# A change to a kernel

A Trainium2 kernel in Tile. Each change is traced through the code before it is run; then its result is given, and at the end why.

## The inputs

From the reference program:

~~~python
kernel_name = 'mk_adj_resnorm_d1_adj_512_9267eb'
def setup_inputs(seed: int = 0):
    np.random.seed(seed)
    _w = jnp.asarray
    def _rec_inputs():
        import jax
        import jax.numpy as jnp
        _gk = jax.random.key(seed)
        x = -0.0002928 + 1 * jax.random.normal(jax.random.fold_in(_gk, 1), (16, 1024, 512), jnp.float32)
        _w = (1.0 + jnp.arange(1024, dtype=jnp.float32)) ** -0.5
        _w = _w / _w.mean()
        _pij = jnp.clip(0.00390625 * _w[:, None] * _w[None, :], 0.0, 1.0)
        _a = jax.random.uniform(jax.random.fold_in(_gk, 2), (1024, 1024)) < _pij
        _af = _a.astype(jnp.float32)
        adj = _af
        return x, adj
    x, adj = _rec_inputs()
    def _L0_gnn_setup():
        import jax, jax.numpy as jnp
        import numpy as np
        B, N, D, H = (4, 2048, 512, 8)
        HD = D // H
        key = jax.random.key(seed)
        ks = jax.random.split(key, 10)
        x = jax.random.normal(ks[0], (B, N, D), dtype=jnp.float32)
        adj = (jax.random.uniform(ks[1], (N, N)) < 0.1).astype(jnp.float32)
        s = 1.0 / np.sqrt(D)
        Wq = jax.random.normal(ks[2], (D, D), dtype=jnp.float32) * s
        Wk = jax.random.normal(ks[3], (D, D), dtype=jnp.float32) * s
        Wv = jax.random.normal(ks[4], (D, D), dtype=jnp.float32) * s
        Wo = jax.random.normal(ks[5], (D, D), dtype=jnp.float32) * s
        bq = jnp.zeros((D,), jnp.float32)
        bk = jnp.zeros((D,), jnp.float32)
        bv = jnp.zeros((D,), jnp.float32)
        bo = jnp.zeros((D,), jnp.float32)
        return {'x': x, 'adj': adj, 'Wq': Wq, 'bq': bq, 'Wk': Wk, 'bk': bk, 'Wv': Wv, 'bv': bv, 'Wo': Wo, 'bo': bo}
    _L0_gnn_all = _L0_gnn_setup()
    _L0_gnn_in = {k: v for k, v in _L0_gnn_all.items() if k in ('Wq', 'bq', 'Wk', 'bk', 'Wv', 'bv', 'Wo', 'bo', )}
    del _L0_gnn_all
    return {
        "x": x,
        "adj": adj,
        "L0_gnn_Wq": _L0_gnn_in["Wq"],
        "L0_gnn_bq": _L0_gnn_in["bq"],
        "L0_gnn_Wk": _L0_gnn_in["Wk"],
        "L0_gnn_bk": _L0_gnn_in["bk"],
        "L0_gnn_Wv": _L0_gnn_in["Wv"],
        "L0_gnn_bv": _L0_gnn_in["bv"],
        "L0_gnn_Wo": _L0_gnn_in["Wo"],
        "L0_gnn_bo": _L0_gnn_in["bo"],
    }
~~~

## The kernel

This version passes the check below. Parts that the changes do not touch are left out, as marked.

~~~python
from contextlib import ExitStack
import concourse.bass as bass
import concourse.tile as tile
from concourse import mybir
from concourse.bass import ds, ts
from concourse.bass_types import dram_disjoint_views
from concourse.masks import make_identity
from concourse._compat import with_exitstack
F32 = mybir.dt.float32
BF16 = mybir.dt.bfloat16
I32 = mybir.dt.int32
AF = mybir.ActivationFunctionType
OP = mybir.AluOpType
AX = mybir.AxisListType
HEADS = 8
EPS = 1e-5
NEG = 1e9
LIMIT = 31.0
RANGE = 1e-25, 1e25
OWN = (2, 1, 2, 3, 4, 5, 5, 7)
BLOCKS = (0, 0, 0, 0, 0, 0, 1, 5)
DEGREE = (8, 8, 8, 8, 8, 8, 16, 80)
AHEAD = 8
KG_BUFS, Q_BUFS, QT_BUFS, PV_BUFS, Y_BUFS = 8, 5, 3, 5, 6
NO_ROW = 65536.0
LONE, ONE_KEY, ONE_KEY_AT, ONE_KEY_LAST = 64, 1, (7, 4), (3, 0)
PAIRED_FROM, SPARED = 2, 56
LONE_TILE, MORE_TILE, MORE_AT = 8, 9, (5, 0)
CUT = 0.0158
LAZY = 2
SPILL = (*(8 * b + t for b in range(4, 12) for t in (3, 6)), 102, 103, 106, 107)
STORED = {*SPILL, *(i for i in range(10, 102) if i % 8 in (2, 5, 7)), *(i for i in range(102, 128) if i % 8 > 1)}
LATE = 12
AHEAD_LAST = 11
ROWS = 3
EARLY = 13
FIRST = 11
LEAD_IN = 39
FRONT_BY = -14
SEGMENT = 64
TOP = 8
ADJ_AT = {-36: (0,), -35: (1, 2), -34: (3, 4), -33: (5,), -32: (6, 7)}
CHECKS_AT = -27
BIAS_AT = -8
MORE_RANKS_AT = -12
LOOK_FROM = -17
REST_FROM = {7: -24, 6: -9}
PRODUCT = 0.86
SUM = 0.87
TRANSPOSE = 0.44
LEAD_SHARE = 3.3
START_SHARE = 2.0
LAST_SHARE = 3.4
BIAS = 0.22
P = 128
def tile_general(tc, ident, W, wk, wv, bias_qk, bo_bc, x, adj, out):
    nc = tc.nc
    B, N, D = x.shape
    HD = D // HEADS
    NPAIR = D // P
    NT = N // P
    HALF = N // 2
    scale = 1.0 / HD ** 0.5
    with tc.tile_pool(name="gwork", bufs=1) as work, tc.tile_pool(name="gsmall", bufs=2) as small, \
            tc.tile_pool(name="gpsum", bufs=1, space=bass.MemoryType.PSUM) as psum:
        W = dict(W)
        for name, w in (("k", wk), ("v", wv)):
            W[name] = work.tile([P, NPAIR, D], F32, name=f"g_w{name}")
            nc.sync.dma_start(W[name], w.rearrange("(c p) e -> p c e", p=P))
        neg_half = work.tile([P, 1], F32, name="g_neg_half")
        nc.gpsimd.memset(neg_half, -0.5)
        with tc.For_i(0, B, 1) as b:
            xs = work.tile([P, NT, D], F32, name="g_x")
            nc.sync.dma_start(xs, x[ds(b, 1), :, :].rearrange("o (t p) d -> p (o t) d", p=P))
            xT = work.tile([P, NPAIR, N], F32, name="g_xT")
            for c in range(NPAIR):
                p = psum.tile([P, 2, HALF], F32, tag="g_big", name=f"g_pxT_{c}", bufs=3)
# ... lines 78 to 80 left out
            v = work.tile([P, NT, D], F32, name="g_v")
            for t in range(NT):
                p = psum.tile([P, 2, HALF], F32, tag="g_big", name=f"g_pv_{t}", bufs=3)
# ... lines 84 to 86 left out
            oT = work.tile([P, NPAIR, N], F32, name="g_oT")
            for hp in range(NPAIR):
                qk = []
                for i, name in enumerate("qk"):
                    p = psum.tile([P, 2, HALF], F32, tag="g_big", name=f"g_p{name}_{hp}", bufs=3)
# ... lines 92 to 97 left out
                    s = work.tile([P, N], F32, tag=f"g_{name}T", name=f"g_{name}T_{hp}")
# ... lines 99 to 105 left out
                for qt in range(NT):
                    m = work.tile([P, N], F32, tag="g_m", name=f"g_m_{hp}_{qt}", bufs=2)
                    nc.sync.dma_start(m, adj[ds(qt * P, P), :])
                    nc.gpsimd.tensor_scalar(m, m, -1.0, NEG, op0=OP.add, op1=OP.mult)
                    av = psum.tile([P, P], F32, tag="g_av", name=f"g_av_{hp}_{qt}")
                    for h in range(2):
                        sc = psum.tile([P, 2, HALF], F32, tag="g_big", name=f"g_sc_{hp}_{qt}_{h}", bufs=3)
# ... lines 113 to 116 left out
                        e = work.tile([P, N], F32, tag="g_e", name=f"g_e_{hp}_{qt}_{h}", bufs=2)
                        st = small.tile([P, 3], F32, name="g_st")
# ... lines 119 to 125 left out
                        pt = psum.tile([P, 2, HALF], F32, tag="g_big", name=f"g_pt_{hp}_{qt}_{h}", bufs=3)
                        for t in range(NT):
                            nc.tensor.transpose(pt[:, t // 4, ts(t % 4, P)], e[:, ts(t, P)], ident)
                        eT = work.tile([P, NT, P], F32, tag="g_eT", name=f"g_eT_{hp}_{qt}_{h}", bufs=2)
# ... lines 130 to 136 left out
            for t in range(NT):
                p = psum.tile([P, 2, HALF], F32, tag="g_big", name=f"g_po_{t}", bufs=3)
# ... lines 139 to 143 left out
                stats = small.tile([P, nc.vector.BN_STATS_DIM], F32, name="g_stats")
                mv = small.tile([P, nc.vector.BN_AGGR_DIM], F32, name="g_mv")
                nc.vector.bn_stats(stats, y)
                nc.vector.bn_aggr(mv, stats)
                rstd = small.tile([P, 1], F32, name="g_rstd")
# ... lines 149 to 167 left out
):
    nc = tc.nc
    B, N, D = x.shape
    HD = D // HEADS
    NPAIR = D // P
    NT = N // P
    HALF = N // 2
# ... lines 175 to 177 left out
    NS = sum(BLOCKS)
    NB = NS + sum(OWN)
    first = [sum(BLOCKS[:t]) for t in range(NT)]
    SHORT = [t for t in range(NT) if not BLOCKS[t]]
    SHORT_KEYS = max(OWN[t] for t in SHORT)
# ... lines 183 to 186 left out
    NK = own[-1] + OWN[-1]
    NBT = NB - OWN[ONE_KEY]
    assert OWN[ONE_KEY] == 1 and BLOCKS[ONE_KEY] == 0
    const = ctx.enter_context(tc.tile_pool(name="const", bufs=1))
    ident = const.tile([P, P], F32, name="ident")
    make_identity(nc, ident)
    W = {}
    for name in "qo":
        W[name] = const.tile([P, NPAIR, D], F32, name=f"w{name}")
    bias_qk = const.tile([P, 2 * NPAIR], F32, name="bias_qk")
    bo_bc = const.tile([P, D], F32, name="bo_bc")
    flag = const.tile([1, 1], I32, name="flag")
    def broadcast(t, v):
        nc.scalar.dma_start(t, bass.AP(tensor=v.tensor, offset=v.offset, ap=[[0, P], [1, D]]))
    def load_w(t, w):
        nc.scalar.dma_start(t, w.rearrange("(c p) e -> p c e", p=P))
    with ExitStack() as main:
        one = main.enter_context(tc.tile_pool(name="one", bufs=1))
        work = main.enter_context(tc.tile_pool(name="work", bufs=1))
        small = main.enter_context(tc.tile_pool(name="small", bufs=4))
        psum = main.enter_context(tc.tile_pool(name="psum", bufs=1, space=bass.MemoryType.PSUM))
        dram = main.enter_context(tc.tile_pool(name="dram", bufs=1, space=bass.MemoryType.DRAM))
        def fill_psum(name):
            return psum.tile([P, HALF], F32, tag="fill", name=name, bufs=4)
        neg_half = one.tile([P, 1], F32, name="neg_half")
        nc.gpsimd.memset(neg_half, -0.5)
        neg_one = one.tile([P, 1], F32, name="neg_one")
        nc.gpsimd.memset(neg_one, -1.0)
        mean = one.tile([P, 1], F32, name="mean")
        nc.gpsimd.memset(mean, 1.0 / N)
        SPAN = N
        place = work.tile([P, SPAN], F32, tag="place", name="place", bufs=1)
        nc.gpsimd.iota(place, pattern=[[1, SPAN]], base=1, channel_multiplier=0, allow_small_or_imprecise_dtypes=True)
        placed = one.tile([P, max(BLOCKS)], F32, name="placed")
        nc.gpsimd.iota(placed, pattern=[[P, max(BLOCKS)]], base=1, channel_multiplier=1, allow_small_or_imprecise_dtypes=True)
        query = one.tile([P, NT], F32, name="query")
        nc.gpsimd.iota(query, pattern=[[P, NT]], base=0, channel_multiplier=1, allow_small_or_imprecise_dtypes=True)
        before = one.tile([P, P], F32, name="before")
        bq_bc = one.tile([P, D], F32, name="bq_bc")
        bk_norm = one.tile([P, 1], F32, name="bk_norm")
        bo_3 = one.tile([P, D], BF16, name="bo_3")
        three = one.tile([P, 1], BF16, name="three")
        B11, B21, B22, T1, T2, T3, T4 = (
            work.tile([P, 2, D], F32, tag=name, name=name, bufs=1) for name in ("b11", "b21", "b22", "t1", "t2", "t3", "t4")
        )
        B12 = [None]
        sums = one.tile([P, NS, P], F32, name="sums")
        key_row, place_row = (one.tile([P, NS + NK + 4], I32, name=name) for name in ("key_row", "place_row"))
        found_place = one.tile([P, NS + NK + 4], F32, name="found_place")
        nc.gpsimd.memset(found_place, NO_ROW)
        last_place = one.tile([1, 1], F32, name="last_place")
        nc.gpsimd.memset(last_place, float(N))
        query_row, query_row0 = (one.tile([P, NS], I32, name=name) for name in ("query_row", "query_row0"))
        absent = one.tile([P, NK + 2], F32, name="absent")
        check = one.tile([P, 2 * NT + 3], F32, name="check")
        nc.gpsimd.memset(check[:, 2 * NT + 2:], 0.0)
        lone_hat = one.tile([P, B // 2], F32, name="lone_hat")
        x_norm = one.tile([P, B], F32, name="x_norm")
        for t in (lone_hat, x_norm):
            nc.gpsimd.memset(t, 0.0)
        wq_norm = one.tile([P, HEADS], F32, name="wq_norm")
        bq_norm = one.tile([P, 1], F32, name="bq_norm")
        lone = one.tile([P, 1], F32, name="lone")
        lone_norm = one.tile([P, PAIRED_FROM], F32, name="lone_norm")
        ends = one.tile([P, 2, B], F32, name="ends")
        asked, ranked = (one.tile([P, NT, 2 + TOP], F32, name=name) for name in ("asked", "ranked"))
        key, rank = (one.tile([P, NT], F32, name=name) for name in ("key", "rank"))
        rank_row = one.tile([P, NT], I32, name="rank_row")
        asked_row = one.tile([P, NT + 4], I32, name="asked_row")
        others = one.tile([P, 4, 2 + TOP], F32, name="others")
        nc.gpsimd.memset(others, 0.0)
        ADJ = []
        gmax = one.tile([P, B], F32, name="gmax")
        solo_rows = [dram.tile([N + 1, 2 * D], F32, name=f"kv_rows_{b}") for b in range(PAIRED_FROM)]
        pair_rows = [dram.tile([2 * (N + 1), 2 * D], F32, name=f"kv_pair_{i}") for i in range(2)]
        pair_views = [dram_disjoint_views(rows, 2) for rows in pair_rows]
        place_of = dram.tile([N + 1, 1], F32, name="place_of")
        more_rows = dram.tile([P, D], F32, name="more_rows")
        mean_rows = dram.tile([B, D], F32, name="mean_rows")
        q_rows = [dram.tile([N, D], F32, name=f"q_rows_{i}") for i in range(ROWS)]
        order = dram.tile([N, 2 + TOP], F32, name="order")
        def kv_of(b):
            if b < PAIRED_FROM:
                return solo_rows[b], 0
            rows = pair_views[b // 2 % 2][b % 2]
            return (rows, N + 1) if b % 2 else (rows[0:N + 1, :], 0)
        def merged(b):
            return b >= PAIRED_FROM and b % 2 == 1
        def tiles_of(b):
            return [t for t in range(NT) if t or b < PAIRED_FROM or merged(b)]
        def number(b, t):
            return b * NT + t if t < NT else -1
        order_views = dram_disjoint_views(order, NT)
        out_views = dram_disjoint_views(out, B * (NT + 2))
        x_rows = x.rearrange("b n d -> (b n) d")
        spill = {i: dram.tile([P, D], F32, name=f"spill_{i}") for i in SPILL}
        residual = {i: dram.tile([P, D], F32, name=f"residual_{i}") for i in sorted(STORED)}
        zeros = work.tile([P, D + HEADS], F32, tag="pv0", name="zeros", bufs=3)
        nc.gpsimd.memset(zeros, 0.0)
        bias_rows = work.tile([2 * NPAIR, D + HEADS], F32, tag="pv0", name="bias_rows", bufs=3)[:, 0:P]
        bv_rows = work.tile([NPAIR, D + HEADS], F32, tag="pv0", name="bv_rows", bufs=3)[:, 0:P]
        def loads():
# ... lines 289 to 292 left out
            B12[0] = work.tile([P, 2, D], F32, tag="kv", name="b12", bufs=5)
# ... lines 294 to 303 left out
            for i in range(1, ROWS):
                nc.scalar.dma_start(q_rows[i][ds(ONE_KEY * P, P), :], zeros[:, 0:D])
                if i % B >= PAIRED_FROM and not merged(i):
                    nc.scalar.dma_start(q_rows[i][0:P, :], zeros[:, 0:D])
            left = P - 8 * (B - PAIRED_FROM)
# ... lines 309 to 322 left out
        def bias_setup():
# ... lines 324 to 326 left out
            bk_bc = work.tile([P, D], F32, tag="y", name="bk_bc", bufs=Y_BUFS)
# ... lines 328 to 330 left out
            bv_col = one.tile([P, NPAIR], F32, name="bv_col")
            nc.vector.tensor_copy(bv_col, pb[:, 2 * NPAIR:3 * NPAIR])
            bvb = work.tile([P, NPAIR, P], F32, tag="y", name="bvb", bufs=Y_BUFS)
            nc.vector.tensor_copy(bvb, bv_col[:, :, None].to_broadcast([P, NPAIR, P]))
            yield
            n4 = small.tile([P, NPAIR], F32, name="bk_norms", bufs=1)
# ... lines 337 to 339 left out
            n8 = small.tile([P, HEADS], F32, name="bq_norms", bufs=1)
# ... lines 341 to 350 left out
        def bias_pieces():
            r = work.tile([P, D], F32, tag="y", name="bo_rest", bufs=Y_BUFS)
# ... lines 353 to 360 left out
            st = small.tile([P, 1], F32, name="two", bufs=1)
            nc.vector.tensor_tensor(st, ident[:, 0:1], ident[:, 32:33], op=OP.add)
            nc.vector.tensor_tensor(three, st, ident[:, 64:65], op=OP.add)
        now, plan, rest, urgent, known, waiting, combined = [0], {}, {}, [], [], [], []
        def later(k, fn):
            plan.setdefault(now[0] + k, []).append(fn)
        def later_last(k, fn):
            rest.setdefault(now[0] + k, []).append(fn)
        def most(t, scratch, copied):
            nc.vector.tensor_tensor(scratch, ADJ[t], place, op=OP.mult)
            nc.vector.max(out=asked[:, t, 2:], in_=scratch)
            nc.scalar.activation(copied, ADJ[t], AF.Copy, accum_out=asked[:, t, 1:2])
        def ranks():
            yield
            for t in range(NT):
                ADJ.append(work.tile([P, N], F32, tag="kvg", name=f"adj_{t}", bufs=KG_BUFS))
# ... lines 377 to 379 left out
            keys, row = (work.tile([P, N], F32, tag="kv", name=name, bufs=5) for name in ("keys", "key_of"))
            while now[0] <= max(ADJ_AT):
                for t in ADJ_AT.get(now[0], ()):
                    most(t, keys, row)
                yield
# ... lines 385 to 393 left out
            def scatter(t):
                nc.gpsimd.indirect_dma_start(
                    out=order_views[t], out_offset=bass.IndirectOffsetOnAxis(ap=rank_row[:, t:t + 1], axis=0),
                    in_=asked[:, t, :], in_offset=None,
                )
# ... lines 399 to 420 left out
            places = work.tile([NT, D], F32, tag="y", name="places", bufs=Y_BUFS)[:, 0:P]
# ... lines 422 to 427 left out
            off = small.tile([P, NT, 1], F32, name="no_key", bufs=1)
# ... lines 429 to 447 left out
        def more_ranks():
            A, M, L, X = range(4)
# ... lines 450 to 459 left out
            w = one.tile([P, 6 + n], F32, name="shifts")
# ... lines 461 to 479 left out
            off = small.tile([P, 4, 1], F32, name="no_key_2", bufs=1)
# ... lines 481 to 491 left out
            for h in range(HEADS):
                sq = work.tile([P, D], F32, tag="ysq", name=f"sq_wq_{h}", bufs=1)[:, 0:NPAIR * HD].rearrange("p (c d) -> p c d", c=NPAIR)
# ... lines 494 to 496 left out
        def lookups():
# ... lines 498 to 501 left out
            for i, group in enumerate(groups):
                while i >= NT and i < len(groups) - 1 and len(SHORT) + i - NT not in listed:
                    yield
                for g in group:
# ... lines 506 to 511 left out
                def copy(lo=lo, hi=hi):
                    if lo == at:
                        nc.vector.scalar_tensor_tensor(
                            found_place[:, at + 1:at + 3], shifts[0].to_broadcast([P, 2]), N + 1.0, found_place[:, at + 1:at + 3],
                            op0=OP.mult, op1=OP.add,
                        )
                        nc.vector.scalar_tensor_tensor(
                            found_place[:, at + 3:], shifts[1], N + 1.0, found_place[:, at + 3:], op0=OP.mult, op1=OP.add
                        )
                    nc.vector.tensor_copy(place_row[:, lo:hi], found_place[:, lo:hi])
                    looked.append(lo)
                later(3, copy)
        shifts, looked = [], []
        def checks():
            for t in range(NT):
                a = ADJ[t]
                nc.scalar.activation(a, a, AF.Square, bias=neg_one, scale=2.0)
                nc.scalar.activation(a, a, AF.Square, bias=neg_one, accum_out=check[:, t:t + 1])
                yield
        listed = set()
        def edges(t):
            nb, J, K = BLOCKS[t], DEGREE[t], OWN[t]
            tag, bufs = ("kvg", KG_BUFS) if J > 16 else ("kv", 5)
            v = work.tile([P, N], F32, tag=tag, name=f"codes_{t}", bufs=bufs)
# ... lines 536 to 542 left out
            st = small.tile([P, 4], F32, name="est")
            deg, end, lim, off = (st[:, i:i + 1] for i in range(4))
            kl = small.tile([P, J + 3], F32, tag=f"kl{J}", name=f"kl_{t}", bufs=1)
            yield
            if J > SEGMENT:
                assert J <= N // SEGMENT * 16 <= D
                found = work.tile([P, D], F32, tag="o", name=f"found_{t}", bufs=2)[:, 0:N // SEGMENT * 16]
# ... lines 550 to 592 left out
            for i0 in range(0, nb, step):
# ... lines 594 to 600 left out
                e = small.tile([P, 2, n], F32, tag=f"ee{n}", name=f"ee_{t}_{i0}", bufs=1)
                m = work.tile([P, D], F32, tag="qk", name=f"em_{t}_{i0}", bufs=2)[:, 0:n * J].rearrange("p (n j) -> p n j", n=n)
# ... lines 603 to 624 left out
        BOTH = {}
        X, XT, SX, KV, VSUM, NRM, Y, OT, PS = {}, {}, {}, {}, {}, {}, {}, {}, {}
        set_up = {}
        def load_x(b, t):
            if b < B:
                if b and not known:
                    waiting.append((b, t))
                    return
                X[b, t] = work.tile([P, D], F32, tag="x", name=f"x_{b}_{t}", bufs=3)
                if b:
                    gather_x(X[b, t], b, t)
                else:
                    nc.sync.dma_start(X[b, t], x[b, ds(t * P, P), :])
        def transpose_x(b, t):
            def pe():
# ... lines 640 to 643 left out
                def out():
                    XT[b, t] = work.tile([P, D], F32, tag="xT", name=f"xT_{b}_{t}", bufs=4)
                    nc.scalar.copy(XT[b, t], p)
                    n = b * NT + t + 3
                    if t == 0 and b >= PAIRED_FROM:
                        if not merged(b):
                            BOTH[b // 2] = work.tile([P, 2, NPAIR, P], F32, tag="place", name=f"both_{b}", bufs=1)
                        nc.scalar.copy(
                            BOTH[b // 2].rearrange("p w c (h n) -> p h c w n", h=2)[:, b % 2],
                            p.rearrange("p (c w n) -> p c w n", c=NPAIR, w=2),
                        )
                        sq = work.tile([P, D], F32, tag="ysq", name=f"sq_x_{b}", bufs=1)
                        nc.scalar.activation(sq[0:LONE, :], xs[0:LONE, :], AF.Square, accum_out=x_norm[0:LONE, b:b + 1])
                    if b * NT + t in STORED:
                        nc.sync.dma_start(residual[b * NT + t], xs)
                        later(2, lambda: load_x(n // NT, n % NT))
                    else:
                        load_x(n // NT, n % NT)
                    if t % 2 and (b, t) != (0, 1):
                        later(1, combine)
                def combine():
                    s = [work.tile([P, HD2], F32, tag=f"s{i}", name=f"s{i}_{b}_{t}", bufs=1 + i // 4) for i in (1, 2, 3, 4)]
                    x0, x1 = XT[b, t - 1], XT[b, t]
                    nc.vector.tensor_tensor(s[0], x1[:, 0:HD2], x1[:, HD2:D], op=OP.add)
                    nc.vector.tensor_tensor(s[2], x0[:, 0:HD2], x1[:, 0:HD2], op=OP.subtract)
                    nc.vector.tensor_tensor(s[1], s[0], x0[:, 0:HD2], op=OP.subtract)
                    nc.vector.tensor_tensor(s[3], x0[:, HD2:D], s[1], op=OP.subtract)
                    SX[b, t // 2] = s
                later(1, out)
            return [(TRANSPOSE, pe, lambda: (b, t) in X)]
        def product(name, lhs, w, out):
            def unit(c):
                if c == 0:
                    PS[name] = fill_psum(name)
                p = PS[name]
                nc.tensor.matmul(p, lhs(c), w[:, c, :], start=(c == 0), stop=(c == NPAIR - 1))
                if c == NPAIR - 1:
                    del PS[name]
                    later(1, lambda: out(p))
            return [(PRODUCT, lambda c=c: unit(c), None) for c in range(NPAIR)]
        def squares(name, s, sums, scale=1.0):
            for h in range(NPAIR):
                sq = work.tile([P, P], BF16, tag="sq", name=f"sq_{name}_{h}", bufs=2)
                nc.scalar.activation(sq, s[:, ts(h, P)], AF.Square, scale=scale, accum_out=sums[:, h:h + 1])
        def norm(b, t, k):
            if b not in NRM:
                NRM[b] = work.tile([P, NT, NPAIR], F32, tag="nrm", name=f"nrm_{b}", bufs=2)
            squares(f"k_{b}_{t}", k, NRM[b][:, t, :])
        def pair(b, j):
            tt = 2 * j, 2 * j + 1
            R = {}
            def new_kv(i):
                KV[b, tt[i]] = work.tile([P, 2 * D], F32, tag="kv", name=f"kv_{b}_{tt[i]}", bufs=5)
                return KV[b, tt[i]]
            def out_q(i, p):
                assert gathered[0] >= start[max(0, b - ROWS + 1)]
                tag, bufs = ("q", 2) if b or j else ("y", Y_BUFS)
                q = work.tile([P, D], F32, tag=tag, name=f"q_{b}_{tt[i]}", bufs=bufs)
                nc.vector.scalar_tensor_tensor(q, p, scale, bq_bc, op0=OP.mult, op1=OP.add)
                later(1, lambda: nc.sync.dma_start(q_rows[b % ROWS][ds(tt[i] * P, P), :], q))
            def out_k(i, p):
                kv = new_kv(i)
                nc.scalar.copy(kv[:, 0:D], p)
                later_last(1, lambda: norm(b, tt[i], kv[:, 0:D]))
            def out_v(i, p):
                nc.scalar.copy(KV[b, tt[i]][:, D:], p)
                send(i)
# ... lines 711 to 723 left out
            def add_v():
                kv = [KV.pop((b, t))[:, D:] for t in tt]
                if j == 0:
                    VSUM[b] = work.tile([P, D], F32, tag="vsum", name=f"vsum_{b}", bufs=1)
                    nc.vector.tensor_tensor(VSUM[b], kv[0], kv[1], op=OP.add)
                else:
                    for v in kv:
                        nc.vector.tensor_tensor(VSUM[b], VSUM[b], v, op=OP.add)
            def mean_pe():
                p = fill_psum(f"pm_{b}")
                nc.tensor.matmul(p[0:1, :], mean, VSUM.pop(b), start=True, stop=True)
                def out():
                    m = work.tile([1, D], F32, tag="q", name=f"mean_{b}", bufs=2)
                    nc.scalar.copy(m, p[0:1, :])
                    rows, base = kv_of(b)
                    nc.sync.dma_start(rows[base + N:base + N + 1, D:], m)
                    set_up[b] = True
                    nc.vector.tensor_reduce(gmax[:, b:b + 1], NRM.pop(b), axis=AX.XY, op=OP.max)
                later(1, out)
            def lone_product():
                def high(a):
                    return a.bitcast(BF16).rearrange("p (n two) -> p n two", two=2)[:, :, 1]
                def pe():
# ... lines 747 to 751 left out
                        )
                    norms = small.tile([P, HEADS], F32, tag="hat", name=f"hat_{b}", bufs=1)
                    def out():
                        for h in range(HEADS):
                            sq = work.tile([P, P], BF16, tag="sq", name=f"sq_hat_{b}_{h}", bufs=2)
                            nc.scalar.activation(
                                sq[:, 0:HD], p[:, ts(h, HD)], AF.Square, scale=scale, accum_out=norms[:, h:h + 1]
                            )
                    later_last(1, out)
                    later(3, lambda: nc.vector.tensor_reduce(lone_hat[:, b // 2:b // 2 + 1], norms, axis=AX.X, op=OP.max))
                return [(4 * BIAS, pe, None)]
            def lhs(i):
                return lambda c: XT[b, tt[i]][:, ts(c, P)]
            q0, q1 = (
                product(f"pq_{b}_{tt[i]}", lhs(i), W["q"], lambda p, i=i: out_q(i, p)) if b == 0 or tt[i] != ONE_KEY else []
                for i in range(2)
            )
            if j == 0 and b >= PAIRED_FROM:
                q0 = []
                if merged(b):
                    q0 = product(f"pq_{b}_0", lambda c: BOTH[b // 2][:, 1, c, :], W["q"], lambda p: out_q(0, p))
                    q0 += lone_product()
            n = b * NT + 2 * j + 2
            xt = [u for t in (n, n + 1) if t < B * NT for u in transpose_x(t // NT, t % NT)]
            if (b, j) == (0, 0):
                def plain(i, name, top, bottom, out):
                    def unit(c):
                        if c == 0:
                            PS[name] = fill_psum(name)
                        w = top() if c < 2 else bottom
                        nc.tensor.matmul(PS[name], XT[b, tt[i]][:, ts(c, P)], w[:, c % 2, :], start=(c == 0), stop=(c == 3))
                        if c == 3:
                            p = PS.pop(name)
                            later(1, lambda: out(i, p))
                    return [(PRODUCT, lambda c=c: unit(c), None) for c in range(NPAIR)]
                units = q0 + q1 + xt
                for i in range(2):
                    units += plain(i, f"pk_{i}", lambda: B11, B21, out_k)
                for i in range(2):
                    units += plain(i, f"pv_{i}", lambda: B12[0], B22, out_v)
                return units
            def a(i, h):
                return XT[b, tt[i]][:, ts(h, HD2)]
            def unit(bank, left, right, first, after, need):
                def pe():
                    if first:
                        R[bank] = fill_psum(f"p{bank}_{b}_{j}") if bank[0] == "p" else psum.tile(
                            [P, HALF], F32, tag=bank, name=f"{bank}_{b}_{j}", bufs=1
                        )
                    l = left()
                    for c in range(2):
                        nc.tensor.matmul(
                            R[bank], l[:, ts(c, P)], right[:, c, :], start=(first and c == 0), stop=(c == 1),
                            skip_group_check=True,
                        )
                    later(1, after)
                return [(2 * PRODUCT, pe, lambda: (need is None or need in R) and (b, j) in SX and bool(combined))]
            def temp(name):
                R[name] = work.tile([P, D], F32, tag=name, name=f"{name}_{b}_{j}", bufs=1)
                return R[name]
            def out_e():
                nc.scalar.copy(temp("e"), R["x"])
            def out_w():
                nc.vector.tensor_tensor(temp("w"), R["p6"], R["e"], op=OP.add)
            def out_g():
                nc.vector.tensor_tensor(temp("g"), R["p7"], R["w"], op=OP.add)
            def out_k1():
                kv = KV[b, tt[1]]
                nc.vector.tensor_tensor(kv[:, 0:D], R["p4"], R["g"], op=OP.add)
                send(1)
                later_last(1, lambda: norm(b, tt[1], kv[:, 0:D]))
            def out_v1():
                nc.vector.tensor_tensor(new_kv(1)[:, D:], R["z"], R["g"], op=OP.add)
                R["v1"] = True
            def out_v0():
                nc.vector.tensor_tensor(KV[b, tt[0]][:, D:], R["z"], R["w"], op=OP.add)
                send(0)
            def s(i):
                return lambda: SX[b, j][i - 1]
            units = []
            units += unit("x", lambda: a(0, 0), B11, True, out_e, None)
            units += unit("p6", s(2), T2, True, out_w, None)
            units += q0
            units += unit("x", lambda: a(0, 1), B21, False, lambda: out_k(0, R["x"]), "e")
            units += unit("p7", s(3), T3, True, out_g, None)
            units += xt
            units += unit("z", s(1), T1, True, out_v1, None)
            units += q1
            units += unit("p4", lambda: a(1, 1), T4, True, out_k1, None)
            units += unit("z", s(4), B22, False, out_v0, "v1")
            return units
        loaded, half, wide = {}, [], []
        def gather_x(y, b, t):
            nc.gpsimd.indirect_dma_start(
                out=y, out_offset=None, in_=x_rows,
                in_offset=bass.IndirectOffsetOnAxis(ap=asked_row[:, t:t + 1], axis=0), element_offset=b * N * D,
            )
        def rows_of(b, t):
            if t == LONE_TILE or t == 0 and merged(b):
                n, col, base = (2 * SPARED, NT + 2, b - 1) if t else (P, NT + 1, b - 1)
            elif t == MORE_TILE:
                n, col, base = (LONE - SPARED) * (B - PAIRED_FROM), NT + 3, 0
            else:
                n, col, base = P, NT if t == ONE_KEY and b >= PAIRED_FROM else t, b
            return n, asked_row[0:n, col:col + 1], base * N * D
        def load_y(b, t, k=None):
            if k is None:
                Y[b, t] = work.tile([P, D], F32, tag="y", name=f"y_{b}_{t}", bufs=Y_BUFS)
            else:
                if k % 2 == 0:
                    tag = ("t1", "t2", "t3", "t4", "b11", "b21", "b22")[k // 2 % 7]
                    wide.append(work.tile([P, 2, D], F32, tag=tag, name=f"y_{b}_{t}", bufs=1))
                Y[b, t] = wide[-1][:, k % 2, :]
            loaded[b, t] = now[0]
            if number(b, t) in STORED:
                nc.sync.dma_start(Y[b, t], residual[b * NT + t])
            else:
                n, rows, offset = rows_of(b, t)
                nc.gpsimd.indirect_dma_start(
                    out=Y[b, t][0:n, :], out_offset=None, in_=x_rows,
                    in_offset=bass.IndirectOffsetOnAxis(ap=rows, axis=0), element_offset=offset,
                )
        def load_lone(b):
            Y[b, "mean"] = work.tile([P, D], F32, tag="y", name=f"means_{b}", bufs=Y_BUFS)
            for i in range(2):
                nc.sync.dma_start(
                    Y[b, "mean"][SPARED * i:SPARED * (i + 1), :], mean_rows[b - 1 + i:b + i, :].to_broadcast([SPARED, D])
                )
            load_y(b, LONE_TILE)
            later(4, lambda: complete(b, LONE_TILE, Y.pop((b, "mean")), True))
        def keep_mean(b, p):
            m = work.tile([1, D], F32, tag="q", name=f"out_mean_{b}", bufs=2)
            nc.scalar.copy(m, p[0:1, :])
            nc.sync.dma_start(mean_rows[b:b + 1, :], m)
            if merged(b):
                later(2, lambda: lone_tiles.append(b))
        def reload(b, t, k):
            OT[b, t] = work.tile([P, D], F32, tag="ewg"[k % 3], name=f"oTs_{b}_{t}", bufs=1)
            nc.sync.dma_start(OT[b, t], spill[b * NT + t])
            load_y(b, t, k)
            later(2, lambda: done.append((b, t)))
        def finish(b, t):
            mean_row = t == ONE_KEY and b >= PAIRED_FROM
            plain = bool(fronts) or mean_row
            biased = not plain and now[0] < total
            if now[0] >= total and not plain:
                nc.vector.tensor_tensor(Y[b, t], Y[b, t], bo_bc, op=OP.add)
            def out(p):
                OT.pop((b, t))
                if mean_row:
                    keep_mean(b, p)
                complete(b, t, p, plain)
            units = product(f"po_{b}_{t}", lambda c: OT[b, t][:, ts(c, P)], W["o"], out)
            if biased:
                def bias():
                    nc.tensor.matmul(
                        PS[f"po_{b}_{t}"], three.to_broadcast([P, P]), bo_3, start=False, stop=False
                    )
                units.insert(2, (BIAS, bias, None))
            return units
        def complete(b, t, p, plain):
            n, rows, offset = rows_of(b, t)
            y, p = Y[b, t][0:n, :], p[0:n, :]
            single = fronts or now[0] > total + 3 or n < P
            if single:
                st = small.tile([P, 5], F32, name="stats", bufs=6)[0:n, :]
            else:
                second = bool(half)
                if not second:
                    half.append([small.tile([P, 2, 5], F32, name="stats_2", bufs=5)])
                st2 = half[0][0]
                st = st2[:, int(second), :]
            if plain:
                nc.vector.tensor_tensor(y, p, y, op=OP.add)
            nc.vector.scalar_tensor_tensor(
                y, bo_bc[0:n, :] if plain else p, 1.0, y, op0=OP.mult, op1=OP.add, accum_out=st[:, 0:1]
            )
            def spread():
                sq = work.tile([P, D], F32, tag="ysq", name=f"ysq_{b}_{t}", bufs=1)
                nc.scalar.activation(sq[0:n, :], y, AF.Square, bias=st[:, 0:1], scale=-float(D), accum_out=st[:, 2:3])
            def variance():
                nc.vector.tensor_scalar(st[:, 2:3], st[:, 2:3], 1.0 / D ** 3, EPS, op0=OP.mult, op1=OP.add)
            def power():
                nc.gpsimd.tensor_tensor(st[:, 3:4], st[:, 2:3], neg_half[0:n, :], op=OP.pow)
            def shift():
                nc.vector.scalar_tensor_tensor(
                    st[:, 4:5], st[:, 0:1], -1.0 / D, st[:, 3:4], op0=OP.mult, op1=OP.mult
                )
            def norm_out():
                nc.scalar.activation(y, y, AF.Identity, bias=st[:, 4:5], scale=st[:, 3:4])
                later(2, store)
            def store():
                nc.gpsimd.indirect_dma_start(
                    out=out_rows[b, t], out_offset=bass.IndirectOffsetOnAxis(ap=rows, axis=0),
                    in_=y, in_offset=None, element_offset=offset,
                )
                del Y[b, t]
            later_last(1, spread)
            if single:
                late = 1 if fronts else 0
                later(2 + late, variance)
                later(3 + late, power)
                later(4 + 2 * late, shift)
                later_last(5 + 2 * late, norm_out)
            elif second:
                later(3, variance)
                mate_shift, mate_norm_out = half.pop()[1]
                def powers():
                    nc.gpsimd.tensor_tensor(
                        st2[:, :, 3:4], st2[:, :, 2:3], neg_half[:, :, None].to_broadcast([P, 2, 1]), op=OP.pow
                    )
                def shifts():
                    mate_shift()
                    shift()
                later(4, powers)
                later(6, shifts)
                later_last(6, mate_norm_out)
                later_last(7, norm_out)
            else:
                later(3, variance)
                mine = half[0]
                mine.append((shift, norm_out))
                def alone():
                    if half and half[0] is mine:
                        half.pop()
                        power()
                        later(2, shift)
                        later_last(3, norm_out)
                later(6, alone)
        KG, QG, PV, PSUM, QT, RDEN, V1 = {}, {}, {}, {}, {}, {}, {}
        def blocks_of(b, t):
            own, deep = list(range(OWN[t])), list(range(OWN[t], OWN[t] + BLOCKS[t]))
            if b == 0 or not deep:
                return own + deep
            spread = max(1, len(own) // (len(deep) + 1))
            left = len(own) - spread * len(deep)
            for j, i in enumerate(deep):
                own.insert(left + j * (spread + 1), i)
            return own
        def batch_blocks(b):
            tiles = [t for t in tiles_of(b) if t != ONE_KEY]
            if b < PAIRED_FROM:
                return [(b, t, i) for t in tiles for i in blocks_of(b, t)]
            last = NT - 1
            spread = [(b, t, i) for t in tiles if not BLOCKS[t] for i in range(OWN[t])]
            spread += [(b, last, i) for i in range(OWN[last])]
            n = len(spread)
            for j in reversed(range(BLOCKS[last])):
                spread.insert((j + 1) * n // (BLOCKS[last] + 1), (b, last, OWN[last] + j))
            return spread + [(b, t, i) for t in tiles if BLOCKS[t] and t != last for i in blocks_of(b, t)]
        blocks = [block for b in range(B) for block in batch_blocks(b)]
        closing = {}
        for n, (b, t, i) in enumerate(blocks):
            closing[b, t] = n
        closes = {n: tile_closed for tile_closed, n in closing.items()}
        tiles_in_order = {b: [closes[n][1] for n in sorted(closes) if closes[n][0] == b] for b in range(B)}
        start = [min(n for n, block in enumerate(blocks) if block[0] == b) for b in range(B)] + [len(blocks)]
        def load_more():
            V1["more"] = work.tile([P, D], F32, tag="qt", name="more", bufs=Q_BUFS)
            nc.sync.dma_start(V1["more"], more_rows)
        def one_key_at(b):
            return ONE_KEY_AT if b < B - 1 else ONE_KEY_LAST
        def gather_q(q, b, rows):
            nc.gpsimd.indirect_dma_start(
                out=q, out_offset=None, in_=q_rows[b % ROWS], in_offset=bass.IndirectOffsetOnAxis(ap=rows, axis=0)
            )
        def gather(n):
            b, t, i = blocks[n]
            assert i < OWN[t] or t in listed
            assert not b or (NS + own[t] if i < OWN[t] else first[t]) in looked
            assert not merged(b) or NS + NK in looked
            at = one_key_at(b)
            if (t, i) == ((at[0], 0) if at[1] else (at[0] - 1, 0)):
                g = NS + own[ONE_KEY] if b < PAIRED_FROM else NS + NK
                V1[b] = work.tile([P, D], F32, tag="qt", name=f"v1_{b}", bufs=Q_BUFS)
                nc.gpsimd.indirect_dma_start(
                    out=V1[b], out_offset=None, in_=kv_of(b)[0],
                    in_offset=bass.IndirectOffsetOnAxis(ap=(place_row if b else key_row)[:, g:g + 1], axis=0),
                    element_offset=kv_of(b)[1] * 2 * D + D, bounds_check=N, oob_is_err=False,
                )
            if merged(b) and (t, i) == (0, 0):
                n2, g2 = 2 * (LONE - SPARED), NS + NK + 3
                more = work.tile([P, D], F32, tag="qt", name=f"more_{b}", bufs=Q_BUFS)
                nc.gpsimd.indirect_dma_start(
                    out=more[0:n2, :], out_offset=None, in_=pair_rows[b // 2 % 2],
                    in_offset=bass.IndirectOffsetOnAxis(ap=place_row[0:n2, g2:g2 + 1], axis=0), element_offset=D,
                )
                first_row = n2 * (b // 2 - PAIRED_FROM // 2)
                later(4, lambda: nc.sync.dma_start(more_rows[first_row:first_row + n2, :], more[0:n2, :]))
                if b == B - 1:
                    later(7, load_more)
            if i == 0:
                tag, bufs = ("qs", QT_BUFS) if fronts or t % 2 else ("x", 3)
                QT[b, t] = work.tile([P, D], F32, tag=tag, name=f"qt_{b}_{t}", bufs=bufs)
# ... lines 1046 to 1049 left out
            if i < OWN[t]:
                g = NS + own[t] + i if t or not merged(b) else NS + NK + 1 + i
            else:
                g = first[t] + i - OWN[t]
                tag, bufs = ("qt", Q_BUFS) if fronts or i % 2 else ("xT", 4)
                QG[n] = work.tile([P, D], F32, tag=tag, name=f"qg_{n}", bufs=bufs)
                gather_q(QG[n], b, (query_row if b else query_row0)[:, g:g + 1])
            tag, bufs = ("kvg", KG_BUFS) if fronts or n % 5 % 2 == 0 else ("kv", 5)
            KG[n] = work.tile([P, 2 * D], F32, tag=tag, name=f"kvg_{n}", bufs=bufs)
# ... lines 1059 to 1064 left out
        S = {}
        QK = {}
        def products(n):
            b, t, i = blocks[n]
            if t == 0 and i == 0 and b < PAIRED_FROM:
                norms = small.tile([P, NPAIR], F32, tag="lone", name=f"lone_{b}", bufs=1)
                later_last(0, lambda q=QT[b, t]: squares(f"q_{b}", q, norms, lone))
                later(2, lambda: nc.vector.tensor_reduce(lone_norm[:, b:b + 1], norms, axis=AX.X, op=OP.max))
            if i < OWN[t]:
                q = QT[b, t] if i < OWN[t] - 1 else QT.pop((b, t))
            else:
                q = QG.pop(n)
            QK[n] = work.tile([P, D], F32, tag="qk", name=f"qk_{n}", bufs=2)
            nc.vector.tensor_tensor(QK[n], q, KG[n][:, 0:D], op=OP.mult)
        def scores(n):
            S[n] = small.tile([P, HEADS], F32, tag="s", name=f"s_{n}", bufs=4)
            nc.vector.tensor_reduce(S[n], QK.pop(n).rearrange("p (h d) -> p h d", d=HD), axis=AX.X, op=OP.add)
        def exponentials(n):
            b, t, i = blocks[n]
            if i == 0:
                PV[n] = work.tile([P, D + HEADS], F32, tag="pv0", name=f"pv_{n}", bufs=3)
            else:
                PV[n] = work.tile([P, D + HEADS], F32, tag="pv", name=f"pv_{n}", bufs=PV_BUFS)
            at = NK + i if t == 0 and merged(b) else own[t] + i
            bias = absent[:, at:at + 1] if i < OWN[t] else 0.0
            nc.scalar.activation(PV[n][:, D:], S.pop(n), AF.Exp, bias=bias)
        def by_act(n):
            b, t, i = blocks[n]
            if 0 < i < OWN[t]:
                return True
            turn_of = b + i if b and i else n
            return n < total - NBT and (turn_of % 2 == 0 or n < NBT // 2)
        def weigh(n):
            v, pv = KG.pop(n), PV[n]
# ... lines 1099 to 1109 left out
        def add_own(n):
            b, t, i = blocks[n]
            pv = PV.pop(n)
            if i == 0:
                PV[b, t] = pv
            else:
                nc.vector.tensor_tensor(PV[b, t], PV[b, t], pv, op=OP.add)
        def add_up(n):
            b, t, i = blocks[n]
            i -= OWN[t]
            if i == 0:
                PSUM[b, t] = psum.tile([P, 2, HALF], F32, tag="sum", name=f"sum_{b}_{t}", bufs=1)
            m, pv = sums[:, first[t] + i, :], PV.pop(n)
            kw = dict(start=(i == 0), stop=(i == BLOCKS[t] - 1))
            nc.tensor.matmul(PSUM[b, t][:, 0, 0:HD2], m, pv[:, 0:HD2], **kw)
            nc.tensor.matmul(PSUM[b, t][:, 1, 0:HD2 + HEADS], m, pv[:, HD2:], **kw)
        def normalise(b, t):
            pv = PV.pop((b, t))
            o = work.tile([P, D], F32, tag="o", name=f"o_{b}_{t}", bufs=2)
            order_of = tiles_in_order[b]
            if t == order_of[0]:
                RDEN[b] = small.tile([P, NT - 1, HEADS], F32, tag="rden", name=f"rden_{b}", bufs=1)[:, 0:len(order_of), :]
# ... lines 1132 to 1152 left out
        def turn(b, t, o):
            def transpose():
# ... lines 1155 to 1157 left out
                def out():
                    OT[b, t] = work.tile([P, D], F32, tag="oT", name=f"oT_{b}_{t}", bufs=LAZY + 2)
                    nc.scalar.copy(OT[b, t], p)
                    if number(b, t) in SPILL:
                        later(1, lambda: nc.sync.dma_start(spill[b * NT + t], OT.pop((b, t))))
                        spilled.append((b, t))
                    else:
                        later(1, lambda: done.append((b, t)))
                later(1, out)
            later(1, lambda: urgent.append(transpose))
            if not fronts:
                coming.append((b, t))
        def guard():
            g = small.tile([P, 8], F32, name="g", bufs=1)
# ... lines 1172 to 1179 left out
            w = small.tile([1, 1], F32, name="wq_max", bufs=1)
            nc.vector.tensor_scalar(w, g[0:1, 7:8], float(N), None, op0=OP.mult)
            yield
            m = small.tile([7, 1], F32, name="gm", bufs=1)
# ... lines 1184 to 1188 left out
            r = small.tile([1, 24], F32, name="r", bufs=1)
# ... lines 1190 to 1206 left out
            nc.vector.tensor_tensor(r[:, 19:20], r[:, 18:19], r[:, 16:17], op=OP.mult)
            while now[0] <= total:
                yield
            g = small.tile([P, 4], F32, name="gr", bufs=1)
# ... lines 1211 to 1225 left out
        done, coming, spilled, gathered, fronts, guarded = [], [], [], [0], [], []
        total = len(blocks)
        def kept_y():
            return sum(t == "mean" or number(b, t) not in SPILL for b, t in Y)
        def load_of(n):
            b, t, i = blocks[n]
            had = 2.0 + (not by_act(min(n + 1, total - 1))) + (0 < i < OWN[t])
            if n == 0 or n - 1 in closes:
                had += 3.0 if BLOCKS[blocks[n - 1][1]] else 1.3
            return had
        def paced(share, n):
            if n >= total:
                return share
            b = blocks[n][0]
            return share * load_of(n) * (start[b + 1] - start[b]) / sum(load_of(m) for m in range(start[b], start[b + 1]))
# ... lines 1241 to 1250 left out
        with tc.manual_schedule():
# ... lines 1252 to 1258 left out
            def needed(b, part):
                b += int(part)
                if b >= B:
                    return fronts_time
                return fronts_by[b - 1] + (part - int(part)) * (fronts_by[b] - fronts_by[b - 1])
# ... lines 1264 to 1268 left out
            n = -LEAD_IN
            while n < total or plan or rest or urgent or done or finishing or spilled or lone_tiles or not guarded:
                now[0] = n
                if n < 0:
                    share = START_SHARE if n > FRONT_BY else LEAD_SHARE if n > -LEAD_IN else TRANSPOSE * 1.5
                elif n >= start[LATE + 1]:
                    share = sum(u[0] for u in fronts) / max(fronts_end - n, 1) + NS * SUM / NBT if fronts else LAST_SHARE
                elif n in start:
# ... lines 1277 to 1279 left out
                    goal = fronts_time - needed(b + 2, ahead / NBT)
                    kept = sum(number(b, t) not in SPILL for t in tiles_of(b))
                    share = (max(0.0, left - goal) + kept * NPAIR * PRODUCT + NS * SUM) / (start[b + 1] - start[b])
                if 0 <= n + 3 < total:
                    exponentials(n + 3)
                if 0 <= n + 4 < total:
                    products(n + 4)
                while gathered[0] < min(n + (AHEAD if fronts else AHEAD_LAST) + 1, total) and blocks[gathered[0]][0] in set_up:
                    gather(gathered[0])
                    gathered[0] += 1
                if 0 <= n + 1 < total and not by_act(n + 1):
                    weigh(n + 1)
                if 0 <= n < total and blocks[n][2] < OWN[blocks[n][1]]:
                    add_own(n)
                if 0 <= n + 4 < total:
                    scores(n + 4)
                if n - 1 in closes:
                    normalise(*closes[n - 1])
                if 0 <= n < total and blocks[n][1:] == one_key_at(blocks[n][0]):
                    turn(blocks[n][0], ONE_KEY, V1.pop(blocks[n][0]))
                if 0 <= n < total and blocks[n] == (B - 1, *MORE_AT):
                    turn(B - 1, MORE_TILE, V1.pop("more"))
                for fn in plan.pop(n, ()):
                    fn()
                if 0 <= n + 2 < total and by_act(n + 2):
                    weigh(n + 2)
                for fn in rest.pop(n, ()):
                    fn()
                credit += paced(share, n) if n >= 0 else share
                if 0 <= n < total and blocks[n][2] >= OWN[blocks[n][1]]:
                    add_up(n)
                    credit -= SUM
                for tile_done in done[:0 if fronts and len(done) < LAZY else 1 if fronts else 2] + coming:
                    if tile_done not in loaded and kept_y() < 5:
                        load_y(*tile_done)
                if lone_tiles and kept_y() < 4:
                    load_lone(lone_tiles.pop(0))
                coming[:] = [t for t in coming if t not in loaded]
                if spilled and not fronts and n > last_reload + 1 and len(Y) - kept_y() < 7:
                    reload(*spilled.pop(0), reloads)
                    reloads, last_reload = reloads + 1, n
                first_unit = True
                while credit > 0 or urgent:
                    if urgent and not (first_unit and fronts):
                        urgent.pop(0)()
                        continue
                    if (
                        not finishing and len(done) > (LAZY if fronts else 0) and n > loaded.get(done[0], n) + 1
                        and n > last_finish + bool(fronts) and not total - 2 <= n < total
                    ):
                        finishing = finish(*done.pop(0))
                        last_finish = n
                    units = finishing or fronts
                    if not units:
                        if urgent:
                            urgent.pop(0)()
                            continue
                        break
                    cost, fn, ready = units[0]
                    if ready and not ready():
                        if urgent:
                            urgent.pop(0)()
# ... lines 1342 to 1358 left out
_INS = ['x', 'adj', 'L0_gnn_Wq', 'L0_gnn_bq', 'L0_gnn_Wk', 'L0_gnn_bk', 'L0_gnn_Wv', 'L0_gnn_bv', 'L0_gnn_Wo', 'L0_gnn_bo']
_OUTS = [((16, 1024, 512), 'float32')]
def kernel(**inputs):
# ... lines 1362 to 1368 left out
    for name in _INS:
        a = _np.ascontiguousarray(inputs[name])
        arrays[f"in_{name}_dram"] = a
        args.append(nc.dram_tensor(f"in_{name}_dram", a.shape, _mybir.dt.from_np(a.dtype), kind="ExternalInput").ap())
    for i, (shape, dtype) in enumerate(_OUTS):
        dt = _mybir.dt.from_np(_np.dtype(dtype))
        args.append(nc.dram_tensor(f"out_{i}_dram", shape, dt, kind="ExternalOutput").ap())
# ... lines 1376 to 1381 left out
~~~

## The check

Each version is built for the chip and then run in the instruction-level simulator with its race detector on. The run must end, and the outputs must be finite and agree with the reference within bounds. A version can fail by a data race, a semaphore race, a deadlock, NaN or inf, wrong values, a read of memory that it has not written, or a refusal by the build. The simulator fills memory that was never written with NaN and refuses most reads of bytes that still belong to an earlier tile. Tile gives a tile its slot at its first write; tiles of one tag take their slots in the order in which the code first writes them, while other ready work may be reordered; a deadlock over slots is found when the kernel is built.

## Change 1, to the kernel above

~~~diff
--- before.py
+++ after.py
@@ -893,8 +893,8 @@
         def finish(b, t):
             mean_row = t == ONE_KEY and b >= PAIRED_FROM
             plain = bool(fronts) or mean_row
-            biased = not plain and now[0] < total
-            if now[0] >= total and not plain:
+            biased = not plain and now[0] < total and number(b, t) in (*SPILL, -1)
+            if not plain and not biased:
                 nc.vector.tensor_tensor(Y[b, t], Y[b, t], bo_bc, op=OP.add)
             def out(p):
                 OT.pop((b, t))
~~~

### Trace

1. The diff has one hunk, in `finish(b, t)`.
   - `biased` gains the condition `number(b, t) in (*SPILL, -1)`.
   - The guard of the in-place add on `Y[b, t]` changes from `now[0] >= total and not plain` to `not plain and not biased`.
   - Touched: `Y[b, t]` (tag "y", or half of a `wide` tile), `bo_bc`, the "fill" PSUM group `po_{b}_{t}`, and the pacing credit.

2. Which tiles change path?
   - `number` gives `b * NT + t` for t < 8, otherwise -1.
   - With `fronts` non-empty, `plain` is true: `biased` is false and the add is skipped, before and after.
   - With `now[0] >= total`, `biased` is false and a non-plain tile takes the add, before and after.
   - Only the region with `fronts` empty and `now[0] < total` differs. There a tile such as (14, 4), number 116, used the PE bias and now takes the Vector add. Tile (12, 6), number 102, is in `SPILL` and keeps the matmul. `MORE_TILE` gives -1 and keeps it too.

3. Is the bias applied exactly once?
   - For 116, `plain` is False and is captured by `out`, so `complete` computes `p * 1.0 + y` with `y` already holding x + bo.
   - The bias matmul is not inserted, so `p` has no bias.
   - For 102, the guard is false because `biased` is true, and `p` holds the bias.
   - For a mean row, `plain` is true: neither branch runs, and `complete` adds `bo_bc` itself.
   - Every case counts one bias. fp32 `bo_bc` replaces a bf16 three-part product, so rounding differs only slightly.

4. Does the full-tile add read unwritten rows?
   - The operand is all of `Y[b, t]`, 128 rows.
   - `MORE_TILE` loads `(64 - 56) * 14` = 112 rows, so rows 112 to 127 would be unwritten. The -1 keeps it off the add while `now[0] < total`.
   - From `total` on it would take the add, exactly as under the old condition, so the hunk opens no new case there.
   - `LONE_TILE` goes from `load_lone` straight to `complete` and never enters `finish`.
   - Every t < 8 reaching the new branch has n = P in `rows_of` (merged t = 0 included), or loads the whole `residual` tile. All 128 rows are written.

5. Is `Y[b, t]` present and loaded when the add is emitted? `finish` is called only if `n > loaded.get(done[0], n) + 1`. An unloaded tile gives n > n + 1, which is false. The load was therefore emitted at least two steps earlier, and Tile supplies the wait on its DMA.

6. Is the Vector operation legal? Both inputs and the output are SBUF fp32 [128, 512] starting at partition 0, which meets the Trainium skill's VectorE advice to start two SBUF inputs in the same quadrant. The add and the later `scalar_tensor_tensor` are both on Vector, in place on one tile. The skill warns that a same-engine read after write needs a wait. Tile tracks that dependency and emits it.

7. Can the earlier Vector wait close a cycle?
   - The add needs Y's load, which may wait for the slot of an older "y" tile.
   - `kept_y() < 5` bounds live entries to 5 after a load (`load_lone` needs < 4 and adds two), against `Y_BUFS` of 6. Entries leave `Y` only when `store` is emitted, so a freed slot exists whose store came earlier in the code.
   - A sync-issued load can sit behind a `reload` of `OT` that waits for matmuls of an earlier spilled tile. Units of the next `finish` start only once `finishing` is empty. `complete` already waited on Vector for the same Y.
   - Between add and `complete`, this tile's own product matmuls do not free the resources its Y load awaits. Likely no new cycle appears.

8. Does the accumulation group still open and close?
   - `product` gives `start` at c = 0 and `stop` at c = 3.
   - The bias matmul, with both false, sat at index 2. Without it the four matmuls form a complete group.
   - `PS[name]` is deleted at c = 3 as before, and nothing later looks it up for these tiles.

9. Does pacing break anything?
   - Each changed tile costs 0.22 less credit, so a unit may be emitted slightly earlier.
   - The loop conditions on `done`, `finishing` and `spilled` still drain.
   - `wide` still holds only spilled tiles: 20 over seven tags of two. Reload k = 14 needs tiles 0 and 1 finished. Fewer than 7 are live then, so at least 8 are finished in FIFO order.
   - Part of the `turn` and credit code is left out; nothing printed there reads `biased`.

10. Weighing: the riskiest new access is the full 128-row read of `Y[b, t]` before `total`. It is closed by the -1 that excludes `MORE_TILE` and by n = P for the rest. The bias count is one on every path, and the waits follow program order. The forecast is a pass, with residual doubt over the shifted schedule.

Verdict before the run: it passes the check (chance of passing: 90 in 100).

### Result

The version passed the check. It also gave the right result on a Trainium2 chip.

## Why change 1 passed

A near version read memory that it had not written, or went out of bounds:

~~~text
RuntimeError: Attempt to read data for sbuf tensor y_15_9_20818 (id: 4581) accessed memory that's potentially conflicting with
  - y_14_6_20228 (line 859, id: 4463)
~~~

From that version to this one:

~~~diff
--- before.py
+++ after.py
@@ -894,5 +894,5 @@
             mean_row = t == ONE_KEY and b >= PAIRED_FROM
             plain = bool(fronts) or mean_row
-            biased = not plain and now[0] < total and number(b, t) in SPILL
+            biased = not plain and now[0] < total and number(b, t) in (*SPILL, -1)
             if not plain and not biased:
                 nc.vector.tensor_tensor(Y[b, t], Y[b, t], bo_bc, op=OP.add)
~~~

The weak place is the last batch's `MORE_TILE`, (15, 9). By the code, `load_y` gathers only `Y[b, t][0:n, :]`, and `rows_of` gives n = (64 - 56) * 14 = 112. The new Vector add in `finish` takes the whole `Y[b, t]`, 128 rows, so rows 112 to 127 would be read without a write.

`number` returns -1 for t = 9. `number(b, t) in (*SPILL, -1)` therefore keeps `biased` true while `now[0] < total`, so the bias goes through the PE matmul and `if not plain and not biased` skips the add. `complete` afterwards reads only `[0:n, :]`. All tiles that do move to the add have t < 8 and 128 loaded rows.

The near version tested `number(b, t) in SPILL`. There -1 fails, and the add runs on (15, 9). Its message names `y_15_9_20818` conflicting with `y_14_6_20228`; both take their slot from tag "y", so the unwritten rows still belonged to the older tile. The deciding rule, that most reads of bytes still belonging to an earlier tile are refused, this Vector add's among them, comes from the check and the message; the row counts come from the code. In the kernel before change 1, `now[0] < total` alone gave this tile the matmul.

The trace in hindsight. Step 4 decided it: 112 loaded rows against a 128-row add, with -1 excluding `MORE_TILE`. The near run failed on exactly that tile.

Step 7 is false in "Entries leave `Y` only when `store` is emitted": `load_lone` also removes the means entry with `Y.pop((b, "mean"))`, as it calls `complete`, before that tile's `store`. The bound of five live entries after a load still holds.

Step 3's "bf16 three-part product" rests partly on `bias_pieces`, and step 9's pacing on left-out credit code. The pass shows that the values and the pacing hold for this schedule, and the chip result was right too. It also settles step 4's open case: since the near version ran the add on (15, 9) and this one did not, that tile finishes before `total`, with `fronts` empty.

To carry over. When a change moves some tiles from a path that reads only the loaded rows to an in-place operation on the whole tile, list every tile that reaches it, including those with special indices, and compare the rows its load writes with the rows the operation reads.
